# A change to a kernel

A Trainium2 kernel in raw Bass. Each change is traced through the code before it is run; then its result is given, and at the end why.

## The inputs

The reference program's inputs, by name, type and shape:

~~~text
x: float32 [100000, 64]
src: int32 [25000]
dst: int32 [25000]
edge_attr_16: float32 [25000, 16]
edge_attr_32: float32 [25000, 32]
edge_attr_4: float32 [25000, 4]
L0_gnn_W1: float32 [64, 80]
L0_gnn_W2: float32 [64, 64]
L0_gnn_attn: float32 [128]
L0_gnn_bias: float32 [64]
L1_gnn_w_l: float32 [3, 64, 64]
L1_gnn_b_l: float32 [3, 64]
L1_gnn_w_r: float32 [3, 64, 64]
L1_gnn_gamma: float32 [3, 64]
L1_gnn_beta: float32 [3, 64]
L1_gnn_w_res: float32 [64, 64]
L1_gnn_b_res: float32 [64]
L1_gnn_w_fc: float32 [64, 64]
L1_gnn_b_fc: float32 [64]
L2_gnn_W_msg: float32 [2, 132, 64]
L2_gnn_b_msg: float32 [2, 64]
L2_gnn_W_ih: float32 [2, 64, 192]
L2_gnn_W_hh: float32 [2, 64, 192]
L2_gnn_b_ih: float32 [2, 192]
L2_gnn_b_hh: float32 [2, 192]
L3_gnn_W1: float32 [160, 128]
L3_gnn_b1: float32 [128]
L3_gnn_W2: float32 [128, 64]
L3_gnn_b2: float32 [64]
L3_gnn_Wn: float32 [64, 64]
L3_gnn_bn: float32 [64]
~~~

## The kernel

This version passes the check below. Parts that the changes do not touch are left out, as marked.

~~~python
from contextlib import ExitStack
import concourse.bass as bass
from concourse import mybir
F32 = mybir.dt.float32
I32 = mybir.dt.int32
ALU = mybir.AluOpType
ACT = mybir.ActivationFunctionType
AX = mybir.AxisListType
P = 128
D = 64
H = 2
COLS = 512
TILE = H * COLS
Q = COLS // P
B = 4
M = 2
EPS = 1e-5
BIG = 1e30
OUTSIDE = 1 << 20
def build(nc, a, out):
    N = a["x"].shape[0]
    E = a["src"].shape[0]
    TM = -(-N // TILE)
    TE = -(-E // TILE)
    SLOTS = TE * TILE
    STRAND = TE * COLS
    PAD = SLOTS - E
    PAD_ROWS = PAD // 5
# ... lines 29 to 34 stand in the diff
    by_row = ["row_product", "row_centred", "row_squared", "row_variance", "row_rstd", "row_normed"]
# ... lines 36 to 41 stand in the diff
        ("src", TE, chain[:-len(norm(5))] + saves + src_row),
        ("d0", TE, gather2 + ["same", "hidden_mm", "small_slope", "leaky", "penalty", "logits", "max_before",
                              "new_weight", "max_step", "max_shift", "log_degree", "inv_degree", "decay_exp",
                              "weight_exp", "weighted", "log_den", "inv_den", "mixed"] + norm(0) + save(1)),
        ("d1", TE, ["turned_in", "mean"] + sage(0) + save(2)),
        ("d2", TE, ["turned_in", "mean"] + sage(1) + save(3)),
        ("d3", TE, ["turned_in", "mean"] + sage(2) + norm(4) + save(4)),
        ("d4", TE, ["turned_in", "turned_edge", "times_degree", "message", "message_in", "reset_sum"] + gru(0)
         + save(5)),
        ("d5", TE, ["turned_in", "turned_edge", "times_degree", "message", "message_in", "reset_sum"] + gru(1)
         + ["summed"] + norm(5) + save(6)),
        ("d6a", TE, ["turned_in", "src_in", "turned_edge", "edge_in", "end_state", "hidden_mm", "hidden_relu0",
                     "hidden_relu1", "message", "message_in"]),
        ("d6b", TE, ["mean"] + by_row),
    ]
    STEP = {"src": (1, 2), "d0": (1, 2), "d1": (2, 1), "d2": (2, 1), "d3": (2, 1), "d4": (2, 1), "d5": (2, 1),
            "d6a": (2, 1), "d6b": (1, 0)}
    last_batches = lambda ph: min(STEP[ph][1], 0 if ph == "d6a" else 1)
    NODES = {ph: f"nodes_{ph}" for ph, (_, batches) in STEP.items() if batches}
    node_batch, n = {}, 0
    for ph, node_ph in NODES.items():
        fours, batches = STEP[ph]
# ... lines 64 to 70 stand in the diff
    tiles_of = {ph: tiles for ph, tiles, _ in PHASES}
    kind_of = lambda stage: stage.rstrip("0123456789")
    kind = lambda ph, stage: ("node_" if is_nodes(ph) else "") + kind_of(stage)
    turn, turns, base, count = {}, {}, {}, {}
    for ph, tiles, stages in PHASES:
        for s in stages:
            k = kind(ph, s)
            turn[ph, s] = turns.get((ph, k), 0)
            turns[ph, k] = turn[ph, s] + 1
        for k in dict.fromkeys(kind(ph, s) for s in stages):
            base[ph, k] = count.get(k, 0)
            count[k] = base[ph, k] + turns[ph, k] * tiles
    ROUNDS = {"src": 10, "d0": 9, "d1": 3, "d2": 3, "d3": 4, "d4": 4, "d5": 5, "d6a": 3, "d6b": 2, "nodes": 9}
    SCANS = [("d0", 4)] + [(f"d{k}", 1) for k in (1, 2, 3)] + [("d4", 2), ("d5", 2), ("d6a", 1), ("d6b", 1)]
    scan_base, n = {}, 0
    for ph, k in SCANS:
# ... lines 87 to 95 left out
    def before(table, ph, b):
        v = 0
        for name, _, _ in PHASES:
# ... lines 99 to 102 left out
    with ExitStack() as ctx:
        def sb(name, shape, dt=F32):
            return ctx.enter_context(nc.sbuf_tensor(name, shape, dt))
# ... lines 106 to 109 left out
        S = {k: sem(k) for k in count}
        loaded = [sem(f"loaded{b}") for b in range(B + M)]
        gathered = [sem(f"gathered{b}") for b in range(B)]
        stored = [sem(f"stored{b}") for b in range(B + M)]
# ... lines 114 to 116 left out
        weights_in, zeroed, consts, prep_pe, prep_dve = (sem(n) for n in (
            "weights_in", "zeroed", "consts", "prep_pe", "prep_dve"))
        zero_pad, rows_in, first_state = (sem(n) for n in ("zero_pad", "rows_in", "first_state"))
        reversed_in = {w: sem(f"reversed_in{w}") for w in (4, 16, 32)}
        pad_filled, pad_put, ids_in, ids_ready, fills, iota_done, id_steps, ident_zero = (
            sem(n) for n in ("pad_filled", "pad_put", "ids_in", "ids_ready", "fills", "iota_done", "id_steps",
# ... lines 123 to 137 left out
        def ring(name, edge, node=0, cols=COLS, dt=F32):
            tiles = [sb(f"{name}{b}", [P, cols], dt) for b in range(edge + node)]
            return tiles[:edge] * (B // edge) + tiles[edge:]
        rows, rows_o, X, Y = (ring(n, B, M) for n in ("rows", "rows_o", "X", "Y"))
        Z, R, W = (ring(n, M, M) for n in "ZRW")
# ... lines 143 to 145 left out
        XS, EF, AG, DN, DC = (ring(n, 2) for n in ("XS", "EF", "AG", "DN", "DC"))
        MX = ring("MX", 2, 0, COLS + 1)
        carry, seam = sb("carry", [P, 1]), sb("seam", [P, 1])
        other = {n: sb(f"other_{n}", [D, 1]) for n in ("max", "degree", "den", "num", "agg")}
        top, shift_own, shift_other, far = (sb(n, [D, 1]) for n in ("top", "shift_own", "shift_other", "far"))
        zpad = sb("zpad", [PAD_ROWS, 5 * 32])
# ... lines 152 to 154 left out
        PA, PB = banks("PA"), banks("PB")
        NT = 10
        names = (["wr0", "wr1", "wr2", "wfc", "wl0", "wl1", "wl2", "wn", "w1x", "w1e", "w2", "wres"]
                 + [f"{n}{t}" for t in range(2) for n in ("msg_s", "msg_d", "msg_e", "ih_r", "ih_z", "ih_n",
                                                          "hh_r", "hh_z", "hh_n")])
        wraw = sb("wraw", [P, len(names), P])
        wat = {n: wraw[:, i, :] for i, n in enumerate(names)}
        wturned = sb("wturned", [P, NT, P])
        wcentred = sb("wcentred", [P, 9, P])
        wc = {n: wcentred[:, i, :] for i, n in enumerate(names[:8] + ["w2"])}
        w3s, w3d, w3e = sb("w3s", [P, P]), sb("w3d", [P, P]), sb("w3e", [P, P])
        w3o = sb("w3o", [P, D])
        ident, ones_block, mean_block, centre = (sb(n, [P, P]) for n in ("ident", "ones_block", "mean_block", "centre"))
        att_f, att_r = sb("att_f", [P, P]), sb("att_r", [P, P])
        ones = sb("ones", [P, COLS])
        eps = sb("eps", [P, 1])
        brow_raw, brow = sb("brow_raw", [P, 2, P]), sb("brow", [P, 2, P])
        V = [sb(f"V{b}", [P, Q * H]) for b in range(B + M)]
        cols = ["bias0", "bl0", "bl1", "bl2", "bfc", "zero", "bn", "b3", "g0", "g1", "g2", "be0", "be1", "be2",
                "bres", "att_f", "att_r", "ih_r0", "ih_z0", "ih_n0", "hh_r0", "hh_z0", "hh_n0",
                "ih_r1", "ih_z1", "ih_n1", "hh_r1", "hh_z1", "hh_n1", "b2"]
        bias = sb("bias", [P, 32])
# ... lines 177 to 185 stand in the diff
                "src_map", "src_slot")}
        NI = 3 * TE * Q
        raw_ids, raw_float, flip = IDS[0][:, 0:NI], SAME[0][:, 0:NI], SAME[1][:, 0:P]
        idf = sb("idf", [P, TE * 8])
        idf2 = sb("idf2", [P, TE * 8])
        fill = sb("fill", [P, 2, TE * 8 + 1], I32)
        zero_map = sb("zero_map", [80, N // 80], I32)
        gi = [sb(f"gi{b}", [P, 16], I32) for b in range(B)]
        gv = [sb(f"gv{b}", [P, 16], I32) for b in range(B)]
        mi = [sb(f"mi{b}", [P, 16], I32) for b in range(B)]
        weight_loads = []
        def load_block(name, src, row=0):
            k, n, f = src.shape
            i = names.index(name)
            for h in range(H):
                weight_loads.append((wraw[h * D + row:h * D + row + k, i:i + n, h * D:h * D + f], src))
# ... lines 202 to 204 left out
        load_block("wfc", one(a["L1_gnn_w_fc"]))
# ... lines 206 to 221 left out
        weight_loads.append((w3o[:, :], a["L3_gnn_W2"]))
        weight_loads.append((b1col[:, :], a["L3_gnn_b1"].rearrange("(f n) -> f n", n=1)))
        matrix = lambda x, n=1: x.rearrange("(n f) -> n f", n=n)
        vectors = {"bias0": matrix(a["L0_gnn_bias"]), "bfc": matrix(a["L1_gnn_b_fc"]),
                   "bres": matrix(a["L1_gnn_b_res"]), "bn": matrix(a["L3_gnn_bn"]), "b2": matrix(a["L3_gnn_b2"]),
                   "att_f": matrix(a["L0_gnn_attn"], 2), "bl0": a["L1_gnn_b_l"], "g0": a["L1_gnn_gamma"],
                   "be0": a["L1_gnn_beta"]}
        for t in range(2):
            vectors |= {f"ih_r{t}": matrix(a["L2_gnn_b_ih"][t], 3), f"hh_r{t}": matrix(a["L2_gnn_b_hh"][t], 3)}
        for name, rows_of in vectors.items():
            i, n = cols.index(name), rows_of.shape[0]
            for h in range(H):
                weight_loads.append((bias_rows[i:i + n, h * D:h * D + D], rows_of))
        n_weight_dmas = len(weight_loads)
        block = ctx.enter_context(nc.Block())
        def take_turns(ph, t, edge_rounds, node_rounds, fresh, last=False):
            fours, batches = STEP[ph]
            pairs = [(t, range(0, 1))] if last else [(t + i * B, bs) for i in range(fours)
                                                     for bs in (range(0, 2), range(2, B))]
            if last:
# ... lines 242 to 246 left out
            stretch = n_edge if last else n_node
# ... lines 248 to 255 left out
        def each_step(eng, ph, edge_rounds, node_rounds=None, peel=False, fresh=lambda: None):
# ... lines 257 to 261 left out
            take_turns(ph, TE - 1, edge_rounds, node_rounds, fresh, last=True)
        def pair_size(t):
            return 1 if isinstance(t, int) and t == TE - 1 else 2
        def sem_of(ph, stage):
            return S[kind(ph, stage)]
        def per(ph):
            return NODE_INC if is_nodes(ph) else 1
        def node_place(ph, at, per_batch):
# ... lines 270 to 272 left out
            return t * (per_batch * batches // (fours * B)) + (node_batch[ph] + j) * per_batch
        def wait(eng, ph, stage, t, b):
            k = kind(ph, stage)
            if is_nodes(ph):
                eng.wait_ge(S[k], node_place(ph, t, NODE_INC * M * turns[ph, k])
                            + NODE_INC * (turn[ph, stage] * M + b - B + 1))
            else:
                eng.wait_ge(S[k], t * turns[ph, k] + (base[ph, k] + turns[ph, k] * (b // 2 * 2)
                                                      + turn[ph, stage] * pair_size(t) + b % 2 + 1))
        def is_peeled(ph):
            return ph in ("src", "d6b")
        def wait_before(eng, ph, stage, t, b, back=B):
# ... lines 285 to 293 left out
        def wait_loaded(eng, ph, t, b):
            if is_nodes(ph):
# ... lines 296 to 300 left out
        def wait_stored(eng, ph, t, b, k):
            if is_nodes(ph):
# ... lines 303 to 322 left out
        def _(pe):
            mm = nc.tensor.matmul
            pe.wait_ge(weights_in, 16 * n_weight_dmas)
            pe.wait_ge(consts, 2)
            for i in range(NT):
                bank = [PA[0], PB[0], PA[1]][i // Q]
                last = nc.tensor.transpose(bank[:, (i % Q) * P:(i % Q + 1) * P], wraw[:, i, :], ident[:, :])
            last = nc.tensor.transpose(PA[B][:, 0:32], bias_rows[:, :], ident[0:32, 0:32])
            last.then_inc(prep_pe, 1)
            pe.wait_ge(prep_dve, 1)
            for i in range(8):
                bank = [PB[1], PA[2]][i // Q]
                mm(bank[:, (i % Q) * P:(i % Q + 1) * P], wturned[:, i, :], centre[:, :], start=True, stop=True)
            mm(PB[2][:, 0:P], wat["w2"], centre[:, :], start=True, stop=True)
# ... lines 337 to 343 stand in the diff
            mm(PB[B][:, 0:NI], flip, raw_float, start=True, stop=True).then_inc(ids_turn, 1)
            pe.wait_ge(ids_turn, 3)
            def row_product(ph, t, bs, order, pairs, waits):
                for b in bs:
                    for w in waits:
                        wait(pe, ph, w, t, b)
                    for q in range(Q):
                        for k, (st, w) in enumerate(pairs):
                            tokens = st[b][:, q * P:(q + 1) * P] if order == "any" else st[b][:, q::Q]
                            last = mm(PA[b][:, q * P:(q + 1) * P], tokens, w, start=(k == 0), stop=(k == len(pairs) - 1))
                    last.then_inc(sem_of(ph, "row_product"), per(ph))
            def turn_in(ph, t, b, src, bank, order, stage):
                for q in range(Q):
                    o = bank[b][:, q * P:(q + 1) * P] if order == "any" else bank[b][:, q::Q]
                    last = nc.tensor.transpose(o, src[b][:, q * P:(q + 1) * P], ident[:, :])
                last.then_inc(sem_of(ph, stage), per(ph))
            def turn_out(ph, t, bs, st, order, level, after):
                for b in bs:
                    wait(pe, ph, after, t, b)
                    for q in range(Q):
                        i = st[b][:, q * P:(q + 1) * P] if order == "any" else st[b][:, q::Q]
                        last = nc.tensor.transpose(PB[b][:, q * P:(q + 1) * P], i, ident[:, :])
                    last.then_inc(sem_of(ph, "turned_out"), per(ph))
            def variance(ph, t, bs, l):
                for b in bs:
                    wait(pe, ph, f"squared{l}", t, b)
                    mm(PB[b][:, :], mean_block[:, :], R[b][:, :], start=True, stop=True)\
                        .then_inc(sem_of(ph, "variance"), per(ph))
            def product(ph, t, bs, bank, pairs, stage, waits):
                for b in bs:
                    for w in waits:
                        wait(pe, ph, w, t, b)
                    for k, (w, st) in enumerate(pairs):
                        last = mm(bank[b][:, :], w, st[b][:, :], start=(k == 0), stop=(k == len(pairs) - 1))
                    last.then_inc(sem_of(ph, stage), per(ph))
            def norm_of(ph, t, bs, l, pairs, waits):
                product(ph, t, bs, PA, pairs, f"centred{l}", waits)
                variance(ph, t, bs, l)
            def sage_layer(ph, t, bs, i, waits, mean):
                st = X if i == 0 else Y
                pairs = [(wc[f"wr{i}"], st)] + ([(wc[f"wl{i}"], AG)] if mean else [])
                norm_of(ph, t, bs, 1 + i, pairs, waits + (["mean"] if mean else []))
                if i == 0:
                    product(ph, t, bs, PB, [(wat["wres"], X)], "residual_mm", ["rstd1"])
            def gates(ph, t, bs, r, st, waits, msg):
                m = lambda g: [(wat[f"ih_{g}{r}"], MSG)] if msg else []
                more = ["message_in"] if msg else []
                product(ph, t, bs, PA, [(wat[f"hh_r{r}"], st)] + m("r"), f"gate_r{r}", waits + more)
                product(ph, t, bs, PB, [(wat[f"hh_z{r}"], st)] + m("z"), f"gate_z{r}", [])
                for b in bs:
                    wait(pe, ph, f"sig_r{r}", t, b)
                    last = mm(PA[b][:, :], wat[f"hh_n{r}"], st[b][:, :], start=True, stop=True)
                    if msg:
                        wait(pe, ph, f"sig_z{r}", t, b)
                        last = mm(PB[b][:, :], wat[f"ih_n{r}"], MSG[b][:, :], start=True, stop=True)
                    last.then_inc(sem_of(ph, "gate_n"), per(ph))
            def chain(ph, t, bs, order, saving):
# ... lines 401 to 403 left out
                for b in bs:
                    (wait_loaded if is_nodes(ph) else wait_gathered)(pe, ph, t, b)
                    if not is_nodes(ph) and not (isinstance(t, int) and t + b < 2):
                        wait_before(pe, ph, "row_normed", t, b, back=2)
                    turn_in(ph, t, b, rows, PB if is_nodes(ph) else PA, order, "turned_in")
                if not is_nodes(ph):
                    yield
                norm_of(ph, t, bs, 0, [(centre[:, :], X)], ["x_in"])
                yield
                out_of(1, X, "normed0")
                sage_layer(ph, t, bs, 0, ["normed0"], False)
                yield
                out_of(2, Y, "added0")
                sage_layer(ph, t, bs, 1, ["added0"], False)
                yield
                out_of(3, Y, "added1")
                sage_layer(ph, t, bs, 2, ["added1"], False)
                yield
                norm_of(ph, t, bs, 4, [(wc["wfc"], Y), (centre[:, :], X)], ["added2"])
# ... lines 423 to 426 left out
                out_of(5, Y, "hidden0")
                gates(ph, t, bs, 1, Y, ["hidden0"] + ["rows_out5"] * saving, False)
                yield
                if is_nodes(ph):
                    norm_of(ph, t, bs, 5, [(centre[:, :], Y)], ["summed"])
                    yield
                    row_product(ph, t, bs, order, [(X, wc["wn"])], ["normed5"])
# ... lines 434 to 473 left out
            def turn_src(ph, t, bs):
                for b in bs:
                    wait_gathered(pe, ph, t, b)
                    wait_loaded(pe, ph, t, b)
                    turn_in(ph, t, b, rows, PA, "edge", "turned_in")
            def sage_phase(ph, i):
                def rounds(t, bs):
                    turn_src(ph, t, bs)
                    yield
                    sage_layer(ph, t, bs, i, [], True)
                    yield
                    if i == 2:
                        norm_of(ph, t, bs, 4, [(wc["wfc"], Y), (centre[:, :], X)], ["added2"])
                        yield
                        turn_out(ph, t, bs, X, "edge", 4, "normed4")
                    else:
                        turn_out(ph, t, bs, Y, "edge", 2 + i, f"added{i}")
# ... lines 491 to 494 left out
            def gru_phase(ph, r):
                st = X if r == 0 else Y
                def rounds(t, bs):
                    turn_src(ph, t, bs)
                    for b in bs:
                        pb_free(ph, t, b)
                        turn_in(ph, t, b, edges, PB, "edge", "turned_edge")
# ... lines 502 to 506 left out
                    product(ph, t, bs, PA, [(wat[f"msg_s{r}"], AG), (wat[f"msg_d{r}"], W), (wat[f"msg_e{r}"], EF)],
# ... lines 508 to 511 left out
                    if r == 1:
                        norm_of(ph, t, bs, 5, [(centre[:, :], Y)], ["summed"])
                        yield
                        turn_out(ph, t, bs, X, "edge", 6, "normed5")
                    else:
                        turn_out(ph, t, bs, Y, "edge", 5, "hidden0")
# ... lines 518 to 525 left out
            def d6a(t, bs):
# ... lines 527 to 530 left out
                for b in bs:
                    wait_scans(pe, "d6a", t, b, 1)
                    wait(pe, "d6a", "edge_in", t, b)
                    for h, bank in enumerate((PA, PB)):
                        r = slice(h * D, h * D + D)
                        mm(bank[b][:, :], w3s[r, :], XS[b][r, :], start=True, stop=False)
                        mm(bank[b][:, :], w3d[r, :], Y[b][r, :], start=False, stop=False)
                        last = mm(bank[b][:, :], w3e[r, :], EF[b][r, :], start=False, stop=True)
                    last.then_inc(S["hidden_mm"], 1)
                yield
                for b in bs:
                    wait(pe, "d6a", "hidden_relu0", t, b)
                    mm(PA[b][0:D, :], w3o[:, :], Z[b][:, :], start=True, stop=True)
                    wait(pe, "d6a", "hidden_relu1", t, b)
                    mm(PA[b][D:P, :], w3o[:, :], W[b][:, :], start=True, stop=True).then_inc(S["message"], 1)
                yield
            each_step(pe, "d6a", d6a, nodes_of("d6a"))
            def d6b(t, bs):
                row_product("d6b", t, bs, "edge", [(X, wc["wn"]), (AG, centre[:, :])], ["mean"])
                yield
                wait(pe, "d6b", "row_centred", t, bs[-1])
                yield
            each_step(pe, "d6b", d6b)
        @block.scalar
        def _(act):
            fn = nc.scalar.activation
            def per_tile(ph, t, bs, stage, waits, op):
                for b in bs:
                    for w in waits:
                        wait(act, ph, w, t, b)
                    op(b).then_inc(sem_of(ph, stage), per(ph))
            tables = {"loaded": None}
            def need_tables(which):
                if tables["loaded"] != which:
# ... lines 565 to 575 stand in the diff
                need_tables(GATES)
                per_tile(ph, t, bs, f"sig_r{r}", [f"gate_r{r}"],
                         lambda b: fn(R[b][:, :], PA[b][:, :], ACT.Sigmoid, bias=gate_b[:, 2 * r:2 * r + 1]))
                per_tile(ph, t, bs, f"sig_z{r}", [f"gate_z{r}"],
                         lambda b: fn(Z[b][:, :], PB[b][:, :], ACT.Sigmoid, bias=gate_b[:, 2 * r + 1:2 * r + 2]))
                per_tile(ph, t, bs, f"tanh{r}", ["reset_sum" if msg else f"reset{r}"],
                         lambda b: fn(R[b][:, :], R[b][:, :], ACT.Tanh, bias=bcol[f"ih_n{r}"]))
            def row_norm(ph, t, bs):
                row_squares(ph, t, bs, "row_centred", Z)
                row_rstd(ph, t, bs)
            def row_squares(ph, t, bs, after, centred):
                need_tables(RSQRT)
                per_tile(ph, t, bs, "row_squared", [after], lambda b: fn(R[b][:, :], centred[b][:, :], ACT.Square))
            def row_rstd(ph, t, bs):
                need_tables(RSQRT)
                per_tile(ph, t, bs, "row_rstd", ["row_variance"],
                         lambda b: fn(V[b][:, :], V[b][:, :], ACT.Abs_reciprocal_sqrt, scale=1.0 / D, bias=eps[:, :]))
            def rows_out(ph, t, bs, level, k):
                for b in bs:
                    wait(act, ph, f"turned_out{level}", t, b)
                    wait_stored(act, ph, t, b, k)
                    fn(rows_o[b][:, :], PB[b][:, :], ACT.Copy).then_inc(sem_of(ph, "rows_out"), per(ph))
# ... lines 598 to 605 left out
            act.wait_ge(prep_dve, 4)
            def chain(ph, t, bs, saving):
# ... lines 608 to 610 left out
                bank = PB if is_nodes(ph) else PA
                per_tile(ph, t, bs, "x_in", ["turned_in"], lambda b: fn(X[b][:, :], bank[b][:, :], ACT.Copy))
                if not is_nodes(ph):
                    yield
                norm_of(ph, t, bs, 0)
                yield
                for i in range(3):
                    out_of(1 + i)
                    norm_of(ph, t, bs, 1 + i)
                    yield
                norm_of(ph, t, bs, 4)
# ... lines 622 to 626 left out
                if is_nodes(ph):
                    norm_of(ph, t, bs, 5)
                    yield
                    row_norm(ph, t, bs)
                else:
                    row_squares(ph, t, bs, "row_product", PA)
# ... lines 633 to 635 left out
            def nodes_of(ph):
                return lambda t: chain(NODES[ph], t, range(B, B + M), False)
            def fresh():
                tables["loaded"] = None
            each_step(act, "src", lambda t, bs: chain("src", t, bs, True), nodes_of("src"), fresh=fresh)
            def edge_inputs(ph, t, bs, dst):
                per_tile(ph, t, bs, "src_in", ["turned_in"], lambda b: fn(XS[b][:, :], PA[b][:, :], ACT.Copy))
                for b in bs if dst is not None else ():
# ... lines 644 to 646 left out
                    fn(dst[b][:, :], PB[b][:, :], ACT.Copy).then_inc(S["x_in"], 1)
                per_tile(ph, t, bs, "edge_in", ["turned_edge"], lambda b: fn(EF[b][:, :], PA[b][:, :], ACT.Copy))
            def d0(t, bs):
# ... lines 650 to 655 left out
                per_tile("d0", t, bs, "weight_exp", ["new_weight"], lambda b: fn(R[b][:, :], R[b][:, :], ACT.Exp))
                per_tile("d0", t, bs, "decay_exp", ["max_shift"], lambda b: fn(DC[b][:, :], DC[b][:, :], ACT.Exp))
                if is_seam(t):
                    act.wait_ge(seamed, SEAM["exponents"])
                    fn(shift_own[:, :], shift_own[:, :], ACT.Exp).then_inc(seam_exp, 1)
                    fn(shift_other[:, :], shift_other[:, :], ACT.Exp).then_inc(seam_exp, 1)
                for b in bs:
# ... lines 663 to 666 left out
                    fn(MSG[b][:, :], DEG[b][:, :], ACT.Ln).then_inc(S["log_degree"], 1)
# ... lines 668 to 672 left out
                for b in bs:
# ... lines 674 to 677 left out
                    fn(W[b][:, :], DN[b][:, :], ACT.Ln).then_inc(S["log_den"], 1)
                per_tile("d0", t, bs, "inv_den", ["log_den"],
                         lambda b: fn(W[b][:, :], W[b][:, :], ACT.Exp, scale=-1.0))
                yield
                norm_of("d0", t, bs, 0)
# ... lines 683 to 686 left out
            def sage_phase(ph, i):
                def rounds(t, bs):
                    yield
                    norm_of(ph, t, bs, 1 + i)
                    yield
                    if i == 2:
                        norm_of(ph, t, bs, 4)
# ... lines 694 to 701 left out
            def gru_phase(ph, r):
                def rounds(t, bs):
                    yield
                    per_tile(ph, t, bs, "message_in", ["message"], lambda b: fn(MSG[b][:, :], PA[b][:, :], ACT.Copy))
# ... lines 706 to 708 left out
                    if r == 1:
                        norm_of(ph, t, bs, 5)
# ... lines 711 to 716 left out
            def d6a(t, bs):
                edge_inputs("d6a", t, bs, None)
                yield
                for h, (bank, hid) in enumerate(((PA, Z), (PB, W))):
                    per_tile("d6a", t, bs, f"hidden_relu{h}", ["hidden_mm"],
                             lambda b: fn(hid[b][:, :], bank[b][:, :], ACT.Relu, bias=b1col[:, :]))
                yield
                for b in bs:
                    act.wait_ge(kept[b], t * (4 * KEEPS["d6a"]) + (1 + before(KEEPS, "d6a", b)))
                    wait(act, "d6a", "message", t, b)
                    fn(MSG[b][:, :], PA[b][:, :], ACT.Copy).then_inc(S["message_in"], 1)
# ... lines 728 to 735 left out
        def _(dve):
# ... lines 737 to 742 left out
            for h in range(H):
                last = v.memset(ones_block[h * D:h * D + D, h * D:h * D + D], 1.0)
            last.then_inc(id_steps, 1)
            dve.wait_ge(id_steps, 1)
            v.tensor_scalar(mean_block[:, :], ones_block[:, :], 1.0 / D, None, ALU.mult).then_inc(id_steps, 1)
            dve.wait_ge(id_steps, 2)
            dve.wait_ge(zeroed, 2)
            v.tensor_tensor(centre[:, :], ident[:, :], mean_block[:, :], ALU.subtract).then_inc(consts, 1)
            dve.wait_ge(prep_pe, 1)
            v.tensor_copy(bias[:, :], PA[B][:, 0:32]).then_inc(id_steps, 1)
            dve.wait_ge(id_steps, 3)
            v.tensor_scalar(att_f[:, :], ones_block[:, :], bcol["att_f"], None, ALU.mult)
            v.tensor_scalar(att_r[:, :], ones_block[:, :], bcol["att_r"], None, ALU.mult)
            i = cols.index("b3")
            v.tensor_tensor(bias[:, i:i + 1], bcol["bn"], bcol["b2"], ALU.add)
            for r in range(2):
                for k, g in enumerate("rz"):
                    v.tensor_tensor(gate_b[:, 2 * r + k:2 * r + k + 1], bcol[f"ih_{g}{r}"], bcol[f"hh_{g}{r}"], ALU.add)
            v.tensor_copy(wturned[:, 0:Q, :], PA[0][:, :].rearrange("p (a b) -> p a b", a=Q))
            v.tensor_copy(wturned[:, 8:NT, :], PA[1][:, 0:2 * P].rearrange("p (a b) -> p a b", a=2))
            v.tensor_copy(wturned[:, Q:7, :], PB[0][:, 0:3 * P].rearrange("p (a b) -> p a b", a=3))
            v.tensor_tensor(wturned[:, 7, :], PB[0][:, 3 * P:4 * P], ident[:, :], ALU.add).then_inc(prep_dve, 1)
            dve.wait_ge(prep_pe, 2)
            v.tensor_copy(wcentred[:, 0:Q, :], PB[1][:, :].rearrange("p (a b) -> p a b", a=Q))
            v.tensor_copy(wcentred[:, Q:8, :], PA[2][:, :].rearrange("p (a b) -> p a b", a=Q))
# ... lines 768 to 779 stand in the diff
            for b in range(B):
                v.memset(DEG[b][:, :], 0.0)
                last = v.memset(edges[b][:, :], 0.0)
            last.then_inc(prep_dve, 1)
            g = lambda n: ids[n][:, :]
            dve.wait_ge(ids_in, 16 * n_id_loads)
            dve.wait_ge(iota_done, 4)
            v.tensor_copy(raw_float, raw_ids).then_inc(ids_turn, 1)
            dve.wait_ge(ids_turn, 2)
            for k, name in enumerate(("dst_of", "dst_after", "src_of")):
                turned = PB[B][:, k * TE * Q:(k + 1) * TE * Q][:, ::-1]
                last = v.tensor_copy(ids_of_strand(name, 1), turned.rearrange("p (g q) -> p g q", q=Q))
            last.then_inc(ids_turn, 1)
            dve.wait_ge(ids_turn, 3)
            v.tensor_tensor(idf[:, :], g("dst_of"), g("dst_after"), ALU.is_equal)
            v.tensor_scalar(g("dst_row"), g("dst_of"), 0.0, None, ALU.max).then_inc(ids_ready, 1)
            dve.wait_ge(ids_ready, 1)
            v.scalar_tensor_tensor(idf2[:, :], g("slot_of"), float(STRAND - 1), idf[:, :], ALU.not_equal, ALU.mult)\
                .then_inc(ids_ready, 1)
            dve.wait_ge(ids_ready, 2)
            v.scalar_tensor_tensor(idf[:, :], g("dst_of"), 0.0, idf2[:, :], ALU.is_lt, ALU.max).then_inc(ids_ready, 1)
            dve.wait_ge(ids_ready, 3)
# ... lines 802 to 812 stand in the diff
                for b in bs:
                    wait(dve, ph, "row_product", t, b)
                    v.tensor_tensor(Z[b][:, :].rearrange("p (q f) -> p q f", q=Q),
                                    PA[b][:, :].rearrange("p (q f) -> p q f", q=Q), row, ALU.add)\
                        .then_inc(sem_of(ph, "row_centred"), per(ph))
                row_sums(ph, t, bs)
                row_scaled(ph, t, bs, Z, rows_free)
            def row_sums(ph, t, bs):
                for b in bs:
                    wait(dve, ph, "row_squared", t, b)
                    v.tensor_reduce(V[b][:, :], R[b][:, :].rearrange("p (g f) -> p g f", f=D), AX.X, ALU.add)\
                        .then_inc(sem_of(ph, "row_variance"), per(ph))
            def row_scaled(ph, t, bs, centred, rows_free):
                for b in bs:
# ... lines 827 to 829 left out
                    v.tensor_tensor(rows_o[b][:, :].rearrange("p (g f) -> p g f", f=D),
                                    centred[b][:, :].rearrange("p (g f) -> p g f", f=D), each, ALU.mult)\
                        .then_inc(sem_of(ph, "row_normed"), per(ph))
            def sage_layer(ph, t, bs, i):
                for b in bs:
                    norm_of(ph, t, [b], 1 + i, Z)
                    wait(dve, ph, f"normed{1 + i}", t, b)
                    v.tensor_scalar(Z[b][:, :], Z[b][:, :], bcol[f"g{i}"], bcol[f"be{i}"], ALU.mult, ALU.add)\
                        .then_inc(sem_of(ph, "scaled_norm"), per(ph))
                    wait(dve, ph, f"scaled_norm{i}", t, b)
                    if i == 0:
                        v.tensor_scalar(Z[b][:, :], Z[b][:, :], 0.0, bcol["bres"], ALU.max, ALU.add)\
                            .then_inc(sem_of(ph, "relu"), per(ph))
                        wait(dve, ph, "relu", t, b)
                        wait(dve, ph, "residual_mm", t, b)
                        op = v.tensor_tensor(Y[b][:, :], PB[b][:, :], Z[b][:, :], ALU.add)
# ... lines 846 to 851 stand in the diff
                for b in bs:
                    wait(dve, ph, f"gate_n{r}", t, b)
                    v.scalar_tensor_tensor(R[b][:, :], PA[b][:, :], bcol[f"hh_n{r}"], R[b][:, :], ALU.add, ALU.mult)\
                        .then_inc(sem_of(ph, "reset"), per(ph))
                    if msg:
                        wait(dve, ph, f"reset{r}", t, b)
                        v.tensor_tensor(R[b][:, :], PB[b][:, :], R[b][:, :], ALU.add)\
                            .then_inc(sem_of(ph, "reset_sum"), per(ph))
                for b in bs:
                    wait(dve, ph, f"tanh{r}", t, b)
                    v.tensor_tensor(tmp[b][:, :], st[b][:, :], R[b][:, :], ALU.subtract)\
                        .then_inc(sem_of(ph, "diff"), per(ph))
                for b in bs:
                    wait(dve, ph, f"diff{r}", t, b)
                    v.tensor_tensor(tmp[b][:, :], tmp[b][:, :], Z[b][:, :], ALU.mult)\
                        .then_inc(sem_of(ph, "scaled"), per(ph))
                for b in bs:
                    wait(dve, ph, f"scaled{r}", t, b)
                    v.tensor_tensor(Y[b][:, :], tmp[b][:, :], R[b][:, :], ALU.add)\
                        .then_inc(sem_of(ph, "hidden"), per(ph))
                if r == 1:
                    for b in bs:
                        wait(dve, ph, "hidden1", t, b)
                        v.tensor_tensor(Y[b][:, :], Y[b][:, :], X[b][:, :], ALU.add)\
                            .then_inc(sem_of(ph, "summed"), per(ph))
            def chain(ph, t, bs):
                if not is_nodes(ph):
                    yield
# ... lines 880 to 886 stand in the diff
                for r in range(2):
                    gates(ph, t, bs, r, False)
                    yield
                if is_nodes(ph):
                    norm_of(ph, t, bs, 5, X)
                    yield
                    row_norm(ph, t, bs, 0, lambda b: wait_stored(dve, ph, t, b, 0))
                else:
                    row_sums(ph, t, bs)
                    yield
                    row_scaled(ph, t, bs, PA, lambda b: wait_stored(dve, ph, t, b, 5))
                yield
            def nodes_of(ph):
                return lambda t: chain(NODES[ph], t, range(B, B + M))
            each_step(dve, "src", lambda t, bs: chain("src", t, bs), nodes_of("src"))
            def scan(ph, t, b, k, dst, decay, data, op0=ALU.mult, op1=ALU.add, shift=0):
                last = COLS - 1 + shift
                n = scan_place(ph, t, b, k)
                dve.wait_ge(scanned, t * scan_base[ph][1] + (n + 1))
                v.tensor_tensor_scan(dst[b][:, shift:shift + COLS], decay[b][:, 0:COLS], data(b)[:, :],
                                     dst[(b - 1) % B][:, last:last + 1], op0, op1).then_inc(scanned, 1)
# ... lines 908 to 911 left out
            def join(ph, b, k, dst, n):
                dve.wait_ge(scanned, scan_place(ph, TE - 1, b, k) + (TE - 1) * scan_base[ph][1] + 2)
                own = dst[b][LO, COLS - 1:COLS]
                seam_step(n + 1, v.tensor_copy(other["agg"][:, :], dst[b][HI, COLS - 1:COLS]))
                seam_step(n + 2, v.scalar_tensor_tensor(own, other["agg"][:, :], seam[LO, :], own, ALU.mult, ALU.add))
            def d0(t, bs):
# ... lines 918 to 930 left out
                for b in bs:
                    wait(dve, ph, "hidden_mm", t, b)
                    wait(dve, ph, "x_in", t, b)
                    v.tensor_scalar(Z[b][:, :], PA[b][:, :], 0.01, None, ALU.mult).then_inc(S["small_slope"], 1)
                    v.scalar_tensor_tensor(W[b][:, :], X[b][:, :], 0.01, X[b][:, :], ALU.mult, ALU.max)
                    wait(dve, ph, "small_slope", t, b)
                    v.tensor_tensor(Z[b][:, :], PA[b][:, :], Z[b][:, :], ALU.max).then_inc(S["leaky"], 1)
                    wait(dve, ph, "same", t, b)
                    v.tensor_scalar(R[b][:, :], SAME[b][:, 0:COLS], -1.0, BIG, ALU.add, ALU.mult).then_inc(S["penalty"], 1)
                yield
                for i in range(2):
                    if i < len(bs):
# ... lines 943 to 945 left out
                        scan(ph, t, b, 0, MX, R, lambda b: PB[b], ALU.add, ALU.max, shift=1)
                        wait_scans(dve, ph, t, b, 1)
                        v.tensor_copy(MX[b][:, 0:1], MX[(b - 1) % B][:, COLS:COLS + 1]).then_inc(S["max_before"], 1)
                        v.tensor_tensor(R[b][:, :], PB[b][:, :], MX[b][:, 1:COLS + 1], ALU.subtract)\
# ... lines 950 to 956 left out
                        if is_seam(t):
# ... lines 958 to 960 left out
                            seam_step(3, v.scalar_tensor_tensor(own, other["degree"][:, :], seam[LO, :], own,
                                                                ALU.mult, ALU.add))
                            own = MX[b][LO, COLS:COLS + 1]
                            seam_step(4, v.tensor_copy(other["max"][:, :], MX[b][HI, COLS:COLS + 1]))
                            seam_step(5, v.tensor_scalar(far[:, :], seam[LO, :], -1.0, BIG, ALU.add, ALU.mult))
                            seam_step(6, v.tensor_tensor(other["max"][:, :], other["max"][:, :], far[:, :], ALU.add))
# ... lines 967 to 970 left out
                for i in range(2):
                    if i < len(bs):
                        b = bs[i]
                        wait(dve, ph, "decay_exp", t, b)
                        v.tensor_tensor(DC[b][:, :], DC[b][:, :], SAME[b][:, 0:COLS], ALU.mult)
                        wait(dve, ph, "weight_exp", t, b)
                        v.tensor_tensor(Z[b][:, :], R[b][:, :], XS[b][:, :], ALU.mult).then_inc(S["weighted"], 1)
# ... lines 978 to 990 left out
                for b in bs:
                    wait_scans(dve, ph, t, b, 4)
                    wait(dve, ph, "inv_den", t, b)
                    v.tensor_tensor(AG[b][:, :], AG_n[b][:, :], W[b][:, :], ALU.mult).then_inc(S["mixed"], 1)
# ... lines 995 to 1002 left out
            v.tensor_scalar(idf2[:, :], g("slot_of"), float(SLOTS + 1), None, ALU.add).then_inc(ids_ready, 1)
            dve.wait_ge(ids_ready, 5)
            v.tensor_tensor(idf2[:, :], idf2[:, :], idf[:, :], ALU.mult).then_inc(ids_ready, 1)
# ... lines 1006 to 1008 left out
            def gather_scan(ph, t, bs, invert):
                for b in bs:
                    wait_loaded(dve, ph, t, b)
                    wait(dve, ph, "turned_in", t, b)
# ... lines 1013 to 1015 left out
                    if invert:
                        wait_scans(dve, ph, t, b, 1)
                        v.tensor_tensor(AG[b][:, :], AGS[b][:, :], DEG[b][:, :], ALU.mult).then_inc(S["mean"], 1)
# ... lines 1019 to 1032 left out
            def gru_phase(ph, r):
                st = X if r == 0 else Y
                def rounds(t, bs):
                    for b in bs:
# ... lines 1037 to 1039 left out
                        wait(dve, ph, "turned_in", t, b)
# ... lines 1041 to 1055 left out
            for b in range(B):
                last = v.memset(edges[b][:, :].rearrange("p (s f) -> p s f", f=D)[:, :, 4:5], 1.0)
            last.then_inc(ones_set, 1)
            gru_phase("d4", 0)
            gru_phase("d5", 1)
            def d6a(t, bs):
                for b in bs:
# ... lines 1063 to 1074 left out
                    v.tensor_tensor_scan(Y[b][:, ::-1], SAME[b][:, 1:COLS + 1][:, ::-1], X[b][:, ::-1],
                                         carry[:, :] if first else Y[(b - 1) % B][:, 0:1],
                                         ALU.mult, ALU.add).then_inc(scanned, 1)
# ... lines 1078 to 1081 left out
            def d6b(t, bs):
                for b in bs:
# ... lines 1084 to 1088 left out
                    v.tensor_tensor(AG[b][:, :], AGS[b][:, :], DEG[b][:, :], ALU.mult).then_inc(S["mean"], 1)
# ... lines 1090 to 1097 left out
        def _(sp):
# ... lines 1099 to 1137 left out
            def next_nodes(ph, at):
                ph = NODES[ph]
                if not is_last(ph, at):
                    wait(sp, ph, "turned_in", at, B + M - 1)
                    settle(sp)
                    load_nodes(first_node(ph, (at[0], at[1] + 1)))
            def store_nodes(ph, at):
                ph = NODES[ph]
                for m in range(M):
# ... lines 1147 to 1149 left out
                    if is_last(ph, at) and m == M - 1:
                        for c in range(M):
                            sp.wait_ge(stored[B + c], 16 * (TM // M - (c == m)) + 1)
                    dma(out[node_rows(first_node(ph, at), m), :].rearrange("(p j) f -> p (j f)", p=P), rows_o[b][:, :])\
                        .then_inc(stored[b], 16)
            def each_step_of_sp(ph, load, store, ready, stores_before, peel=False):
# ... lines 1156 to 1160 left out
                def step(t):
                    for i in range(fours):
# ... lines 1163 to 1170 left out
                        last = isinstance(at, int) and at == TE - 1 - B
# ... lines 1172 to 1232 left out
            sp.wait_ge(prep_dve, 4)
# ... lines 1234 to 1295 left out
            for b in range(B, B + M):
                sp.wait_ge(stored[b], 16 * (TM // M) + 1)
        @block.gpsimd
        def _(gp):
# ... lines 1300 to 1309 left out
            g.memset(ident[:, :], 0.0).then_inc(ident_zero, 1)
# ... lines 1311 to 1351 left out
            def gather_tile(ph, sources, t, b, per_tile, done):
                if not (isinstance(t, int) and ph == "src" and t == 0):
                    gp.wait_ge(gathered[b], t * (4 * GATHERS[ph]) + before(GATHERS, ph, b))
                    if ph == "src":
                        gp.wait_ge(S["turned_in"], t + (b // 2 * 2 - B + b % 2 + 1))
                    else:
                        wait_before(gp, ph, "turned_in", t, b)
# ... lines 1359 to 1389 left out
            wait_phase(gp, "src", "turned_in")
# ... lines 1391 to 1404 left out
            def last_gather(t, b, n):
                gp.wait_ge(gathered[b], t * (4 * GATHERS["d6a"]) + (before(GATHERS, "d6a", b)))
                wait_before(gp, "d6a", "turned_in", t, b)
# ... lines 1408 to 1429 left out
            for b in range(B, B + M):
                gp.wait_ge(stored[b], 16 * (TM // M) + 1)
# ... lines 1432 to 1452 left out
~~~

## The check

Each version is built for the chip and then run in the instruction-level simulator with its race detector on. The run must end, and the outputs must be finite and agree with the reference within bounds. A version can fail by a data race, a semaphore race, a deadlock, NaN or inf, wrong values, a read of memory that it has not written, or a refusal by the build. The simulator fills memory that was never written with NaN and refuses most reads of bytes that still belong to an earlier tile.

## Change 1, to the kernel above

~~~diff
--- before.py
+++ after.py
@@ -29,6 +29,7 @@
     assert PAD % 5 == 0 and PAD_ROWS <= P and PAD < STRAND and N < OUTSIDE and N % 8 == 0
     norm = lambda l: [f"{s}{l}" for s in ("centred", "squared", "variance", "rstd", "normed")]
     sage = lambda i: norm(1 + i) + [f"scaled_norm{i}", f"added{i}"] + (["residual_mm", "relu"] if i == 0 else [])
+    node_sage = lambda i: norm(1 + i) + [f"scaled{i}", f"added{i}"] + (["residual_mm"] if i == 0 else [])
     gru = lambda r: [f"{s}{r}" for s in ("gate_r", "gate_z", "gate_n", "sig_r", "sig_z", "reset", "tanh",
                                          "diff", "scaled", "hidden")]
     src_row = ["row_product", "row_squared", "row_variance", "row_rstd", "row_normed"]
@@ -36,6 +37,8 @@
     save = lambda l: [f"turned_out{l}", f"rows_out{l}"]
     chain = (["turned_in", "x_in"] + norm(0) + sage(0) + sage(1) + sage(2) + norm(4) + gru(0) + gru(1)
              + ["summed"] + norm(5))
+    node_chain = (["turned_in", "x_in"] + norm(0) + node_sage(0) + node_sage(1) + node_sage(2) + norm(4) + gru(0)
+                  + gru(1) + ["summed"] + norm(5))
     saves = sum((save(l) for l in range(1, 6)), [])
     gather2 = ["turned_in", "turned_dst", "src_in", "x_in", "turned_edge", "edge_in"]
     PHASES = [
@@ -64,7 +67,7 @@
         assert TE % (fours * B) == 1
         node_batch[node_ph] = n
         n += (TE - 1) // (fours * B) * batches + last_batches(ph)
-        PHASES.append((node_ph, M * (n - node_batch[node_ph]), chain + by_row))
+        PHASES.append((node_ph, M * (n - node_batch[node_ph]), node_chain + by_row))
     assert n * M == TM
     is_nodes = lambda ph: ph.startswith("nodes_")
     NODE_INC = 4
@@ -177,9 +180,14 @@
         bias_rows = sb("bias_rows", [32, P])
         bcol = {n: bias[:, i:i + 1] for i, n in enumerate(cols)}
         NC = 8
+        shift = sb("shift", [P, 3])
+        less_beta = sb("less_beta", [P, 3])
+        node_bcent = sb("node_bcent", [P, 3])
         bcent = sb("bcent", [P, NC])
         b1col = sb("b1col", [P, 1])
         gate_b = sb("gate_b", [P, 4])
+        def centre_bias(ph, l):
+            return node_bcent[:, l - 2:l - 1] if is_nodes(ph) and l in (2, 3, 4) else bcent[:, norm_bias[l]:norm_bias[l] + 1]
         norm_bias = {0: 0, 1: 1, 2: 2, 3: 3, 4: 4, 5: 5, 6: 6, "6d": 7}
         ids = {n: sb(n, [P, TE * 8], I32) for n in
                ("dst_of", "dst_after", "src_of", "src_rows", "dst_row", "put_row", "slot1", "slot_of",
@@ -337,7 +345,9 @@
             mm(PB[2][:, P:P + NC], centre[:, :], bias[:, 0:NC], start=True, stop=True).then_inc(prep_pe, 1)
             pe.wait_ge(prep_dve, 2)
             for i in range(2):
-                last = mm(PB[1][:, i * P:(i + 1) * P], brow_raw[:, i, :], ident[:, :], start=True, stop=True)
+                mm(PB[1][:, i * P:(i + 1) * P], brow_raw[:, i, :], ident[:, :], start=True, stop=True)
+            for i, n in enumerate(("wr1", "wr2", "wfc")):
+                last = mm(PB[1][:, 2 * P + i:2 * P + i + 1], wc[n], shift[:, i:i + 1], start=True, stop=True)
             last.then_inc(prep_pe, 1)
             pe.wait_ge(prep_dve, 3)
             pe.wait_ge(ids_turn, 1)
@@ -565,11 +575,10 @@
                     nc.scalar.preload_act_table_set(which)
                 tables["loaded"] = which
             RSQRT, LOG_EXP, GATES = "abs_reciprocal_sqrt_and_small", "natural_log_exp_and_others", "sigmoid_and_others"
-            def norm_of(ph, t, bs, l, bias_id=None):
+            def norm_of(ph, t, bs, l):
                 need_tables(RSQRT)
-                c = norm_bias[l if bias_id is None else bias_id]
                 per_tile(ph, t, bs, f"squared{l}", [f"centred{l}"],
-                         lambda b: fn(R[b][:, :], PA[b][:, :], ACT.Square, bias=bcent[:, c:c + 1]))
+                         lambda b: fn(R[b][:, :], PA[b][:, :], ACT.Square, bias=centre_bias(ph, l)))
                 per_tile(ph, t, bs, f"rstd{l}", [f"variance{l}"],
                          lambda b: fn(R[b][:, :], PB[b][:, :], ACT.Abs_reciprocal_sqrt, bias=eps[:, :]))
             def gates(ph, t, bs, r, msg):
@@ -768,12 +777,21 @@
             v.tensor_copy(wcentred[:, 8, :], PB[2][:, 0:P])
             v.tensor_copy(bcent[:, :], PB[2][:, P:P + NC]).then_inc(id_steps, 1)
             dve.wait_ge(id_steps, 4)
+            v.tensor_tensor(shift[:, 0:1], bcol["be0"], bcol["bres"], ALU.add).then_inc(id_steps, 1)
+            dve.wait_ge(id_steps, 5)
+            v.tensor_tensor(shift[:, 1:2], shift[:, 0:1], bcol["be1"], ALU.add).then_inc(id_steps, 1)
+            dve.wait_ge(id_steps, 6)
+            v.tensor_tensor(shift[:, 2:3], shift[:, 1:2], bcol["be2"], ALU.add).then_inc(id_steps, 1)
+            dve.wait_ge(id_steps, 7)
+            i = cols.index("be0")
+            v.tensor_scalar(less_beta[:, :], bias[:, i:i + 3], -1.0, None, ALU.mult)
             for i in range(2):
                 c = norm_bias[(6, "6d")[i]]
                 last = v.tensor_scalar(brow_raw[:, i, :], ones[:, 0:P], bcent[:, c:c + 1], None, ALU.mult)
             last.then_inc(prep_dve, 1)
             dve.wait_ge(prep_pe, 3)
-            v.tensor_copy(brow[:, :, :], PB[1][:, 0:2 * P].rearrange("p (i f) -> p i f", i=2)).then_inc(prep_dve, 1)
+            v.tensor_copy(brow[:, :, :], PB[1][:, 0:2 * P].rearrange("p (i f) -> p i f", i=2))
+            v.tensor_tensor(node_bcent[:, :], PB[1][:, 2 * P:2 * P + 3], bcent[:, 2:5], ALU.add).then_inc(prep_dve, 1)
             for b in range(2):
                 for buf in (MX, DN, AG, EF):
                     v.memset(buf[b][:, :], 0.0)
@@ -802,11 +820,10 @@
             v.scalar_tensor_tensor(g("put_row"), idf[:, :], float(OUTSIDE), g("dst_of"), ALU.mult, ALU.add)\
                 .then_inc(ids_ready, 1)
             dve.wait_ge(ids_ready, 4)
-            def norm_of(ph, t, bs, l, dst, bias_id=None):
-                c = norm_bias[l if bias_id is None else bias_id]
+            def norm_of(ph, t, bs, l, dst):
                 for b in bs:
                     wait(dve, ph, f"rstd{l}", t, b)
-                    v.scalar_tensor_tensor(dst[b][:, :], PA[b][:, :], bcent[:, c:c + 1], R[b][:, :], ALU.add, ALU.mult)\
+                    v.scalar_tensor_tensor(dst[b][:, :], PA[b][:, :], centre_bias(ph, l), R[b][:, :], ALU.add, ALU.mult)\
                         .then_inc(sem_of(ph, "normed"), per(ph))
             def row_norm(ph, t, bs, bias_id, rows_free):
                 row = brow[:, bias_id:bias_id + 1, :].to_broadcast([P, Q, P])
@@ -846,6 +863,22 @@
                     else:
                         op = v.scalar_tensor_tensor(Y[b][:, :], Z[b][:, :], 0.0, Y[b][:, :], ALU.max, ALU.add)
                     op.then_inc(sem_of(ph, "added"), per(ph))
+            def node_sage_layer(ph, t, bs, i):
+                l = 1 + i
+                for b in bs:
+                    wait(dve, ph, f"centred{l}", t, b)
+                    v.tensor_scalar(Z[b][:, :], PA[b][:, :], centre_bias(ph, l), bcol[f"g{i}"], ALU.add, ALU.mult)\
+                        .then_inc(sem_of(ph, "scaled"), per(ph))
+                for b in bs:
+                    wait(dve, ph, f"scaled{i}", t, b)
+                    wait(dve, ph, f"rstd{l}", t, b)
+                    v.tensor_tensor(Z[b][:, :], Z[b][:, :], R[b][:, :], ALU.mult).then_inc(sem_of(ph, "normed"), per(ph))
+                    wait(dve, ph, f"normed{l}", t, b)
+                    if i == 0:
+                        wait(dve, ph, "residual_mm", t, b)
+                    kept_part = PB if i == 0 else Y
+                    v.scalar_tensor_tensor(Y[b][:, :], Z[b][:, :], less_beta[:, i:i + 1], kept_part[b][:, :],
+                                           ALU.max, ALU.add).then_inc(sem_of(ph, "added"), per(ph))
             def gates(ph, t, bs, r, msg):
                 st = X if r == 0 else Y
                 tmp = Y if r == 0 else W
@@ -880,7 +913,7 @@
                 norm_of(ph, t, bs, 0, X)
                 yield
                 for i in range(3):
-                    sage_layer(ph, t, bs, i)
+                    (node_sage_layer if is_nodes(ph) else sage_layer)(ph, t, bs, i)
                     yield
                 norm_of(ph, t, bs, 4, X)
                 yield
~~~

### Trace

1. The hunks, in the diff's order.
 - `node_sage(i)`: a new stage list, `norm(1+i)`, `scaled{i}`, `added{i}`, plus `residual_mm` for i = 0.
 - `node_chain`: the chain rebuilt with `node_sage`.
 - `PHASES.append`: node phases now use `node_chain + by_row`, which changes `turn`, `turns`, `base` and `count` for the `node_*` semaphores.
 - SBUF `shift`, `less_beta`, `node_bcent`, each [P, 3]; function `centre_bias`.
 - PE prep: three one-column matmuls into PB[1] columns 256..258.
 - ACT `norm_of`: bias comes from `centre_bias`.
 - DVE prep: three adds with `id_steps` 5, 6, 7, then `less_beta`, and `node_bcent` from PB[1] with `prep_dve`.
 - DVE `norm_of`: the same bias change.
 - DVE `node_sage_layer`: reads PA, R, PB or Y; writes Z, Y; increments `node_scaled`, `node_normed`, `node_added`.
 - DVE `chain`: node phases call it.

2. Prep on PE. Are `shift` and `wc` written before the new matmuls? `wcentred` and `bcent` are written before `id_steps` reaches 4. The three `shift` adds follow with waits on 5, 6 and 7. `prep_dve` then becomes 2, and PE runs `pe.wait_ge(prep_dve, 2)` before the matmuls. `wc[n]` is [P, P] and `shift[:, i:i+1]` is [P, 1], so the output is [P, 1] in PB[1] at columns 256, 257, 258. Each `start=True` clears only the bank's bits, not data, as the Trainium skill's PSUM page states, and none of these products accumulates. The earlier contents of PB[1] were copied to `wcentred` before `prep_dve` 2. Closed.

3. Prep on DVE after `prep_pe` 3. `brow` reads columns 0..255 and `node_bcent` reads 256..258, plus `bcent[:, 2:5]`. One input is in PSUM and one in SBUF, which is legal on VectorE. The removed `then_inc` on `brow` moved to the later `node_bcent` instruction, so `prep_dve` still counts 3 there and the final 4 is unchanged. ACT waits for 4 before using `node_bcent`. Whether another engine uses an `id_steps` value of 5 or more is in left-out lines.

4. Is the algebra right? Layer 0 stores max(z, -be0) + residual, which is relu(z + be0) - be0 + residual. The true Y equals the stored value plus be0 + bres, which is `shift[:, 0]`. Layers 1 and 2 add be1 and be2. `centre_bias` for l = 2, 3, 4 adds wr1, wr2 and wfc times those shifts to `bcent` columns 2, 3, 4. The norm of l = 4 also uses X, which has no shift. The gates use the shifted Y only through `norm_of(4)` into X, and `gates(0)` writes Y with `tmp = Y`. Values close.

5. PSUM in `node_sage_layer`. ACT's `squared{l}` and DVE's new `tensor_scalar(Z, PA, ...)` both wait only for `centred{l}`, so both may read PA[b] in the same span. The Trainium skill's PSUM page says two engines reading one bank × quadrant at once collide, reads against reads included. As data these are two reads, with no write unordered against them. Whether the race detector counts a read pair is not shown, so this is a possible fault only.

6. Stage names. `node_sage(0)` yields `scaled0`, `node_sage(1)` yields `scaled1`, `node_sage(2)` yields `scaled2`. Does any other stage of `node_chain` bear such a name? `gru = lambda r: [f"{s}{r}" for s in (... "diff", "scaled", "hidden")]` yields `scaled0` for `gru(0)` and `scaled1` for `gru(1)`. The old list used `scaled_norm{i}`, whose kind is `scaled_norm`, distinct from `scaled`.

7. Run the table loop for `nodes_src`, kind `node_scaled`:
 - `scaled0` from the sage layer: turn 0, turns 1.
 - `scaled1`: turn 1, turns 2.
 - `scaled2`: turn 2, turns 3.
 - `scaled0` from gru(0): `turn[ph, s] = turns.get((ph, k), 0)` overwrites it with 3, turns 4.
 - `scaled1` from gru(1): overwritten with 4, turns 5.
 So `turn["nodes_src", "scaled0"]` is 3, though the layer makes the first increments of the batch.

8. First node batch on DVE, b = 4 and 5, layer i = 0. The first loop waits for `centred1`, then issues two `tensor_scalar`, each with `.then_inc(sem_of(ph, "scaled"), per(ph))`, and `per` gives NODE_INC = 4. `S["node_scaled"]` reaches 8.

9. The second loop calls `wait(dve, ph, "scaled0", t, 4)`. The node branch of `wait` asks for the place of the batch plus `NODE_INC * (turn * M + b - B + 1)`. With turn 3 this is 4 * (3 * 2 + 4 - 4 + 1) = 28. For the first batch the place is 0 if `node_place` starts at the first batch, since `node_batch` for `nodes_src` is 0. The value present is 8.

10. Can anything else raise the semaphore from 8 to 28? The printed increments of kind `scaled` in a node phase are in `node_sage_layer` and in DVE `gates`, both on the DVE stream. The next ones are layer 1 (to 16), layer 2 (to 24) and gru 0 (to 32), all behind this wait in program order. Edge phases use `S["scaled"]`, a different key, because `kind` adds `node_`. The edge rounds interleaved by `take_turns` do not help. DVE therefore waits on itself.

11. Would a later batch differ? A middle batch n adds 4 * M * 5 = 40 per batch to the place, and the five uses per batch give 5 * 8 = 40 increments, so the totals agree but the deficit of 20 recurs. The last batch is the same. The first batch already stops.

12. Consequences for other engines. PE waits for `added0` of the node batch before layer 1, and ACT waits for `centred2`; neither can proceed. Edge steps need DVE as well, so every engine comes to rest. `node_normed` and `node_added` have unique names per layer, and their counts are consistent.

13. Weighing. The self-wait on `node_scaled` (28 wanted, 8 present) holds on every schedule and is met in the first node batch. The read pair on PA of step 5 occurs slightly earlier in time but conflicts no data and depends on overlap. Prep and algebra close. The forecast is that the run stops in a deadlock on the vector queue.

Verdict before the run: it deadlocks (chance of passing: 3 in 100).

### Result

The version failed with a data race.

~~~text
PsumBankConflict: PSUM bank conflict (core 0): DVE READ(PA2) and the earlier Activation READ(PA2) both use PSUM bank 2, partitions 0-31, and nothing orders them: the earlier instruction is Activation instruction #49 and engine DVE is only synchronized with Activation instructions through #48.
Prior Instruction I-5388 : ACT Activation out=[dt.float32@R2_set:[[512, 128], [1, 512]]] in=[dt.float32@PA2_set:[[512, 128], [1, 512]], dt.float32@bcent_set+1:[[8, 128], [1, 1]], 1, 0] func=ActivationFunctionType.Square  update:S[node_squared]+=4
Current Instruction I-8866 : DVE TensorScalarPtr out=[dt.float32@Z2_set:[[512, 128], [1, 512]]] in=[dt.float32@PA2_set:[[512, 128], [1, 512]], dt.float32@bcent_set+1:[[8, 128], [1, 1]], dt.float32@bias_set+8:[[32, 128], [1, 1]]] op0=AluOpType.add reverse0=False op1=AluOpType.mult reverse1=False apply_transpose=False is_tensor_scalar_addr=False is_scalar_tensor_tensor=False is_tensor_tensor_scan=False negate_second_output=False  update:S[node_scaled]+=4
~~~

## Trying a fix

Step 5 found it: Activation #49 is `squared1` on PA2 and DVE's `tensor_scalar` waits only for `centred1`, leaving DVE at #48. Waiting for `squared{l}` orders them. Behind it stands the self-wait of steps 7 to 10, so the layer's stage needs its own kind, `scaled_norm`.

~~~diff
--- before.py
+++ after.py
@@ -30,5 +30,5 @@
     norm = lambda l: [f"{s}{l}" for s in ("centred", "squared", "variance", "rstd", "normed")]
     sage = lambda i: norm(1 + i) + [f"scaled_norm{i}", f"added{i}"] + (["residual_mm", "relu"] if i == 0 else [])
-    node_sage = lambda i: norm(1 + i) + [f"scaled{i}", f"added{i}"] + (["residual_mm"] if i == 0 else [])
+    node_sage = lambda i: norm(1 + i) + [f"scaled_norm{i}", f"added{i}"] + (["residual_mm"] if i == 0 else [])
     gru = lambda r: [f"{s}{r}" for s in ("gate_r", "gate_z", "gate_n", "sig_r", "sig_z", "reset", "tanh",
                                          "diff", "scaled", "hidden")]
@@ -867,9 +867,9 @@
                 l = 1 + i
                 for b in bs:
-                    wait(dve, ph, f"centred{l}", t, b)
+                    wait(dve, ph, f"squared{l}", t, b)
                     v.tensor_scalar(Z[b][:, :], PA[b][:, :], centre_bias(ph, l), bcol[f"g{i}"], ALU.add, ALU.mult)\
-                        .then_inc(sem_of(ph, "scaled"), per(ph))
-                for b in bs:
-                    wait(dve, ph, f"scaled{i}", t, b)
+                        .then_inc(sem_of(ph, "scaled_norm"), per(ph))
+                for b in bs:
+                    wait(dve, ph, f"scaled_norm{i}", t, b)
                     wait(dve, ph, f"rstd{l}", t, b)
                     v.tensor_tensor(Z[b][:, :], Z[b][:, :], R[b][:, :], ALU.mult).then_inc(sem_of(ph, "normed"), per(ph))
~~~

`squared{l}` follows `centred{l}` on ACT, so it covers PE's write of PA as well and adds no cycle: ACT squares both tiles without needing DVE. `node_scaled_norm` has three turns of 8 per batch, matching the three layers, and `node_scaled` returns to the two GRU uses. The remaining risks are `id_steps` waits in left-out lines and rounding differences from the folded shifts; neither looks likely to break the check. Chance of passing: 88 in 100.

The patched version passed the check.

The pass confirms that the two changes together clear the check; neither was run alone, so the rename to `scaled_norm` rests on the trace's count, and the patched version was not run on a chip. Waiting for `squared{l}` cures the fault. It gives up the overlap of DVE's `tensor_scalar` with ACT's `Square` on one tile, but keeps that product ahead of the wait for `rstd{l}`, as in change 1.

## Why change 1 failed

The rule is in the message and on the Trainium skill's PSUM page: two engines may not use one bank × quadrant at once, reads against reads included. Before the change, the node `norm_of` on DVE waited for `rstd{l}`. That comes after `variance{l}`, for which PE waits on `squared{l}`, so ACT's read had ended. A chip can be harmed, where the two reads overlap in time: the page reports that colliding reads raise `PSUM_COLLISION` and mostly return wrong data.

The trace in hindsight. Step 5 found the exact pair, then let it go: "As data these are two reads", and "a possible fault only". The page that the step cited includes reads against reads, and the check reports the pair when nothing orders it, so the missing order was enough to fail the version.

Step 13 ranked the self-wait first, although the conflicting read stands in the first loop, ahead of `wait(dve, ph, f"scaled{i}", t, b)`. It also said the read pair "conflicts no data", against the page's measured wrong reads.

Steps 6 to 11 hold. The deadlock they derive follows from the code, with `node_place`, part of which is left out, read as in step 9, but was never seen in a run, since the conflict stopped the version first. The patched version does not have it: the stage is renamed `scaled_norm{i}`, a kind that no other stage of `node_chain` uses.

To carry over. When a change lets two engines use one PSUM bank in the same quadrant, require an order between the two uses, reads included. Two readers released by the same producer's semaphore, with nothing between them, are one such case.
